# A change to a kernel

A Trainium2 kernel in Tile. Each change is traced through the code before it is run; then its result is given, and at the end why.

## The inputs

From the reference program:

~~~python
kernel_name = 'mk_conv_seq_d2_conv_nchw256_82dc86'
~~~

The reference program's inputs, by name, type and shape:

~~~text
x: float32 [2, 256, 64, 64]
L0_conv_conv_w: float32 [64, 256, 3, 3]
L0_conv_conv_b: float32 [64]
L0_conv_bn_gamma: float32 [64]
L0_conv_bn_beta: float32 [64]
L0_conv_bn_mean: float32 [64]
L0_conv_bn_var: float32 [64]
L0_conv_prelu_w: float32 [1]
L1_conv_g_w: float32 [128, 256]
L1_conv_g_b: float32 [128]
L1_conv_theta_w: float32 [128, 256]
L1_conv_theta_b: float32 [128]
L1_conv_phi_w: float32 [128, 256]
L1_conv_phi_b: float32 [128]
L1_conv_wf_w: float32 [1, 256]
L1_conv_wf_b: float32 [1]
L1_conv_wz_w: float32 [256, 128]
L1_conv_wz_b: float32 [256]
L1_conv_bn_gamma: float32 [256]
L1_conv_bn_beta: float32 [256]
L1_conv_bn_mean: float32 [256]
L1_conv_bn_var: float32 [256]
~~~

## The kernel

This version passes the check below. Parts that the changes do not touch are left out, as marked.

~~~python
from contextlib import ExitStack
import concourse.bass as bass
from concourse import mybir
from concourse.bass import ds, ts
from concourse.masks import make_identity
from concourse._compat import with_exitstack
F32 = mybir.dt.float32
BF16 = mybir.dt.bfloat16
I32 = mybir.dt.int32
U32 = mybir.dt.uint32
I16 = mybir.dt.int16
AF = mybir.ActivationFunctionType
ALU = mybir.AluOpType
AX = mybir.AxisListType
PSUM = bass.MemoryType.PSUM
DRAM = bass.MemoryType.DRAM
P = 128
HW = 64
N = HW * HW
CB = 512
NCB = N // CB
NT = N // P
CT = 2
CR = 64
CI = 128
G = 2
EPS = 1e-5
HALVINGS = 26
# ... lines 29 to 40 stand in the diff
    nc = tc.nc
    with ExitStack() as keep:
        flag = keep.enter_context(tc.tile_pool(name="flag", bufs=1))
        rows_i = flag.tile([1, 1], I32, name="rows_i")
        sparse_path(tc, a, out, rows_i)
        n = nc.values_load(
            rows_i[0:1, 0:1],
            min_val=0,
            max_val=1 << 16,
# ... lines 50 to 56 left out
class Beside:
    def __init__(self):
        self.pieces, self.now = [], 0.0
    def add(self, at, piece):
        self.pieces.append((at + self.now, piece))
        self.pieces.sort(key=lambda p: p[0])
    def step(self, dt):
        self.now += dt
        while self.pieces and self.pieces[0][0] <= self.now:
            self.pieces.pop(0)[1]()
    def rest(self):
        while self.pieces:
            self.pieces.pop(0)[1]()
@with_exitstack
def sparse_path(ctx: ExitStack, tc, a, out, rows_i):
    nc = tc.nc
    x = a["x"]
    B = x.shape[0]
    const = ctx.enter_context(tc.tile_pool(name="const", bufs=1))
    xpool = ctx.enter_context(tc.tile_pool(name="xpool", bufs=1))
    one = ctx.enter_context(tc.tile_pool(name="one", bufs=1))
    room = ctx.enter_context(tc.tile_pool(name="room", bufs=1))
    work = ctx.enter_context(tc.tile_pool(name="work", bufs=2))
    small = ctx.enter_context(tc.tile_pool(name="small", bufs=1))
    dram = ctx.enter_context(tc.tile_pool(name="dram", bufs=1, space=DRAM))
# ... lines 82 to 92 stand in the diff
        xv = x[b].rearrange("(k p) n -> p k n", p=P)
        for r0, r1 in PARTS:
            for kc in range(CT):
                cols = ds(r0 * HW, (r1 - r0) * HW)
                nc.sync.dma_start(out=x_sb[:, kc, cols], in_=xv[:, kc, cols])
        xs.append(x_sb)
    v1 = const.tile([P, 5, CT], F32, name="v1")
    nc.sync.dma_start(out=v1, in_=a["vec1"])
    vci = const.tile([P, 5], F32, name="vci")
    nc.sync.dma_start(out=vci, in_=a["vec_ci"])
    gw_sb = const.tile([P, CT, CG], F32, name="gw_sb")
    nc.sync.dma_start(out=gw_sb[:, :, 0:CI], in_=a["g_wt"].rearrange("(k p) o -> p k o", p=P))
    gb_sb = const.tile([P, CG], F32, name="gb_sb")
    nc.sync.dma_start(out=gb_sb[:, 0:CI], in_=a["g_b"].to_broadcast((P, CI)))
    wz_sb = const.tile([P, CT * P], F32, name="wz_sb")
    nc.sync.dma_start(out=wz_sb, in_=a["wz_wt"])
    tp = room.tile([P, 3, CT * P], F32, name="tp", tag="S6")
# ... lines 110 to 112 left out
    s1 = const.tile([P, CT], F32, name="s1")
    b1 = const.tile([P, CT], F32, name="b1")
    wb = tp[:, 2].rearrange("p (d o) -> p d o", d=2)
    wc = small.tile([P, CT, CI], F32, name="wc", tag="wc")
    def weights():
        nc.vector.tensor_scalar_add(s1, v1[:, 4, :], EPS)
        nc.scalar.activation(s1, s1, AF.Sqrt)
        nc.vector.reciprocal(s1, s1)
        nc.vector.tensor_mul(s1, s1, v1[:, 1, :])
        nc.vector.tensor_sub(b1, v1[:, 0, :], v1[:, 3, :])
        nc.vector.tensor_mul(b1, b1, s1)
        nc.vector.tensor_add(b1, b1, v1[:, 2, :])
        for d in range(2):
            nc.vector.tensor_copy(wb[:, d], vci[:, 2 + d : 3 + d].to_broadcast([P, CI]))
        for kc in range(CT):
            nc.vector.tensor_copy(wc[:, kc], b1[:, kc : kc + 1].to_broadcast([P, CI]))
    def weight_products():
        pw = ps_av.tile([P, 2, CT + 1], F32, name="pw", tag="av")
        for kc in range(CT):
            nc.tensor.matmul(pw[:, 0, kc : kc + 1], lhsT=ph_sb[:, ts(kc, P)], rhs=vci[:, 3:4], start=True, stop=True)
# ... lines 133 to 139 stand in the diff
        pc = ps_av.tile([P, CG], F32, name="pc", tag="av")
        for kc in range(CT):
            nc.tensor.matmul(pc, lhsT=wc[:, kc], rhs=gw_sb[:, kc], start=(kc == 0), stop=(kc == CT - 1))
# ... lines 143 to 149 stand in the diff
            u, v = us[:, 0, kc], us[:, 1, kc]
            nc.vector.tensor_add(v, w5[:, kc, :, 0], w5[:, kc, :, 2])
            nc.vector.tensor_add(u, v, w5[:, kc, :, 1])
            nc.vector.tensor_sub(v, v, w5[:, kc, :, 1])
        nc.vector.tensor_scalar_mul(us, us, 0.5)
    def taps(j, kc, dy):
        return us[:, j - 1, kc, dy] if j in (1, 2) else w5[:, kc, dy, j - j // 2]
    def combine(b, vs, part, engine, edge, between=lambda: None):
        r0, r1 = PARTS[part]
        xe = xs[b].rearrange("p k (h w d) -> p k h w d", w=HH, d=2)[:, :, r0:r1]
        x0, x1 = xe[:, :, :, :, 0], xe[:, :, :, :, 1]
        v = [t[:, :, r0:r1] for t in vs]
# ... lines 162 to 176 left out
    def pairs(b):
        return [room.tile([P, CT, HW, HH], F32, name=f"v{j}_{b}", tag=f"S{j}") for j in range(4)]
    def conv(b, vs, beside, ahead):
        e = room.tile([P, NCB, CB], F32, name=f"e_{b}", tag=f"S{4 + b}")
        R = CB // HW
        for jp in range(NCB // 2):
            ahead(jp)
            ps = ps_sim.tile([P, 4, R * HH], F32, name=f"cv_{b}_{jp}", tag="sim")
            for j in (0, 3, 1, 2):
                for i, (dy, kc) in enumerate((dy, kc) for dy in (1, 0, 2) for kc in range(CT)):
                    for h in range(2):
                        r = R * (2 * jp + h)
                        r0, r1 = max(r, 1 - dy), min(r + R, HW + 1 - dy)
                        nc.tensor.matmul(
                            ps[ts(h, CR), j, (r0 - r) * HH : (r1 - r) * HH],
                            lhsT=taps(j, kc, dy),
                            rhs=vs[j][:, kc, r0 + dy - 1 : r1 + dy - 1],
# ... lines 194 to 196 left out
                    beside.step(0.44)
            c = work.tile([P, 2, R * HH], F32, name=f"c_{b}_{jp}", tag="wa")
            nc.scalar.activation(c[:, 0], ps[:, 1], AF.Identity, bias=b0, scale=s0)
            nc.scalar.activation(c[:, 1], ps[:, 2], AF.Identity, scale=s0)
            y = work.tile([P, R * HH, 2], F32, name=f"y_{b}_{jp}", tag="wb")
# ... lines 202 to 206 left out
            t = work.tile([P, CB], F32, name=f"t_{b}_{jp}", tag="wa")
# ... lines 208 to 212 left out
    def thresholds(b, e, beside):
# ... lines 214 to 217 left out
            ps = ps_sim.tile([P, 2, 4, P], F32, name=f"tr_{b}_{jp}", tag="sim")
# ... lines 219 to 223 left out
            es = work.tile([P, 2, 4, CR], F32, name=f"es_{b}_{jp}", tag="wa")
# ... lines 225 to 227 left out
            sq = work.tile([P, 2, 4, CR], F32, name=f"sq_{b}_{jp}", tag="wb")
# ... lines 229 to 235 left out
        lim = small.tile([P, NT], F32, name=f"lim_{b}", tag="lim", bufs=2)
# ... lines 237 to 239 left out
        ps = ps_sim.tile([P, UN], F32, name=f"{name}_{b}_{q}", tag="sim")
# ... lines 241 to 263 left out
        nc.vector.tensor_tensor(tot, tot, lim.rearrange(two, d=2)[:, :, 0], ALU.is_le)
# ... lines 265 to 272 left out
    def listed(b, et, flag, got, beside, where):
        d = {}
        def counts():
            pp = ps_av.tile([P, 3, P], F32, name=f"pp_{b}", tag="av")
            nc.tensor.matmul(pp[:, 0, 0:NT], lhsT=tri, rhs=flag, start=True, stop=True)
            nc.tensor.matmul(pp[:, 1, 0:NT], lhsT=onesq, rhs=flag, start=True, stop=True)
            nc.tensor.transpose(pp[0:NT, 2], flag, ident)
            run = small.tile([P, NT], F32, name=f"run_{b}", tag="run")
            nc.vector.tensor_tensor_scan(run, onesq[:, 0:NT], pp[:, 1, 0:NT], 0.0, ALU.mult, ALU.add)
            nc.vector.tensor_scalar(left[:, b, 0:1], run[:, NT - 1 : NT], float(KB * P), None, ALU.is_gt)
            pos = small.tile([P, NT], F32, name=f"pos_{b}", tag="pos")
            nc.vector.tensor_sub(pos, run, pp[:, 1, 0:NT])
            nc.vector.tensor_add(pos, pos, pp[:, 0, 0:NT])
            keep = small.tile([NT, P], BF16, name=f"keep_{b}", tag="keep")
            nc.vector.tensor_scalar(keep, pp[0:NT, 2], -1.0, 2.0, ALU.mult, ALU.add)
            hi = small.tile([P, NT], F32, name=f"hi_{b}", tag="hi")
            nc.vector.tensor_scalar(hi, pos, float(P), None, ALU.is_ge)
            for k in range(2, KB):
                nc.vector.scalar_tensor_tensor(hi, pos, float(k * P), hi, ALU.is_ge, ALU.add)
            lo = small.tile([P, NT], F32, name=f"lo_{b}", tag="lo")
            nc.vector.scalar_tensor_tensor(lo, hi, -float(P), pos, ALU.mult, ALU.add)
            off = small.tile([P, NT], F32, name=f"off_{b}", tag="off")
            nc.vector.tensor_scalar(off, flag, -float(2 * N), float(2 * N), ALU.mult, ALU.add)
            nc.vector.tensor_add(lo, lo, off)
            om = room.tile([P, 2, N], BF16, name=f"om_{b}", tag="S6")
            ohl = om[:, 0].rearrange("p (t q) -> p t q", q=P)
            nc.vector.tensor_tensor(
                ohl,
                iota[:, None, :].to_broadcast([P, NT, P]),
                lo[:, :, None].to_broadcast([P, NT, P]),
                ALU.is_equal,
            )
            ohh = small.tile([P, NT, KB], F32, name=f"ohh_{b}", tag="ohh")
            nc.vector.tensor_tensor(
                ohh,
                iota[:, None, 0:KB].to_broadcast([P, NT, KB]),
                hi[:, :, None].to_broadcast([P, NT, KB]),
                ALU.is_equal,
            )
            val = small.tile([P, NT, 3, KB], BF16, name=f"val_{b}", tag="val")
            nc.vector.tensor_mul(val[:, :, 0], ohh, iota[:, 0:NT, None].to_broadcast([P, NT, KB]))
            nc.vector.tensor_scalar(val[:, :, 1], ohh, lane, None, ALU.mult)
            nc.vector.tensor_copy(val[:, :, 2], ohh)
            d.update(ohl=ohl, val=val, keep=keep, mask=om[:, 1])
        def keeping():
            kd = dram.tile([1, N], BF16, name=f"kd_{b}")
            nc.sync.dma_start(out=kd.rearrange("o (t p) -> (o t) p", p=P), in_=d["keep"])
            mask = d["mask"]
            nc.sync.dma_start(out=mask, in_=kd.to_broadcast((P, N)))
            got["mask"] = mask
        def numbers():
            ohl, val = d["ohl"], d["val"]
            pj = ps_av.tile([P, 3, KB], F32, name=f"pj_{b}", tag="av")
            for t in range(NT):
                nc.tensor.matmul(pj, lhsT=ohl[:, t], rhs=val[:, t], start=(t == 0), stop=(t == NT - 1))
            lst = small.tile([P, 3, KB], F32, name=f"lst_{b}", tag="lst")
            nc.vector.tensor_copy(lst, pj)
            row = small.tile([P, KB], F32, name=f"row_{b}", tag="row")
# ... lines 331 to 337 stand in the diff
                nc.gpsimd.indirect_dma_start(out=eb[:, k, 0], out_offset=None, in_=et, in_offset=at)
            for k in range(KB):
                at = bass.IndirectOffsetOnAxis(ap=idx[:, k : k + 1], axis=0)
                nc.gpsimd.indirect_dma_start(
                    out=xb[:, k],
                    out_offset=None,
                    in_=a["xt"].rearrange("b n c -> (b n) c"),
                    in_offset=at,
                    element_offset=b * N * CT * P,
                )
            d.update(lst=lst, xb=xb, eb=eb)
            keeping()
        def columns():
            xb, eb = d["xb"], d["eb"]
            nc.scalar.copy(eb[:, :, 1], eb[:, :, 0])
            pe = ps_av.tile([P, KB, P], F32, name=f"pe_{b}", tag="av")
            for k in range(KB):
                nc.tensor.transpose(pe[:, k], eb[:, k].rearrange("p d c -> p (d c)"), ident)
            ec = one.tile([P, KB, P], F32, name=f"ec_{b}", tag="ec")
            nc.scalar.copy(ec, pe)
            for k in range(KB):
                nc.scalar.mul(xb[:, k], xb[:, k], d["lst"][:, 2, k : k + 1])
            got.update(xb=xb, ec=ec)
        beside.add(where, counts)
        beside.add(where + 11.0, numbers)
        beside.add(where + 28.0, columns)
    def doubled(b, got, beside, at, gap):
        def part(ct, q):
            held = small.tile([P, 1], F32, name=f"held_{b}_{ct}_{q}", tag="held")
            nc.gpsimd.tensor_copy(held, beside.mark)
            xq = xs[b][:, ct, ts(q, UN)]
            nc.gpsimd.tensor_tensor(out=xq, in0=xq, in1=got["mask"][:, ts(q, UN)], op=ALU.mult)
        for q in range(NU):
            for ct in range(CT):
                beside.add(at + (CT * q + ct) * gap, lambda ct=ct, q=q: part(ct, q))
    def rows(b, e, got, beside, pace):
        mq = one.tile([P, KB, NU * 8], F32, name=f"mq_{b}", tag="mq")
        m8 = small.tile([P, KB, 8], F32, name=f"m8_{b}", tag="m8")
        zs = [room.tile([P, N], F32, name=f"z_{b}_{k}", tag=f"S{k}") for k in range(KB)]
        got.update(zs=zs)
        nbs = {}
        def one_unit(k, q):
            ps = unit(b, e, f"rw{k}", lambda h: got["ec"][ts(h, CR), k], q)
            nc.scalar.copy(zs[k][:, ts(q, UN)], ps)
            nc.vector.max(mq[:, k, ts(q, 8)], zs[k][:, ts(q, UN)])
        def threshold(k):
            nc.vector.max(m8[:, k], mq[:, k])
            z8 = small.tile([P, 8], F32, name=f"z8_{b}_{k}", tag="z8", bufs=2)
# ... lines 386 to 389 left out
            tau = small.tile([P, 1], F32, name=f"tau_{b}_{k}", tag="tau", bufs=2)
            nc.vector.tensor_reduce(tau, cs, AX.X, ALU.max)
            nc.vector.tensor_tensor(left[:, b, 1 + k : 2 + k], z8[:, 7:8], tau, ALU.is_gt)
            nb = small.tile([P, 1], F32, name=f"nb_{b}_{k}", tag="nb", bufs=4)
            nc.vector.scalar_tensor_tensor(nb, tau, -1.0, m8[:, k, 0:1], ALU.mult, ALU.subtract)
            nbs[k] = nb
        def relu(k, q):
            z = zs[k][:, ts(q, UN)]
            if q % 2 == 0:
                nc.scalar.activation(z, z, AF.Relu, bias=nbs[k])
            else:
                nc.vector.tensor_scalar(z, z, nbs[k], 0.0, ALU.add, ALU.max)
        for k in range(KB):
            for q in range(NU):
                beside.add((k * NU + q) * pace, lambda k=k, q=q: one_unit(k, q))
            beside.add((k + 1) * NU * pace, lambda k=k: threshold(k))
            for q in range(NU):
                beside.add(((k + 1) * NU + q) * pace + 0.3, lambda k=k, q=q: relu(k, q))
    def attend(b, got, beside):
        xb, zs = got["xb"], got["zs"]
        for j in range(NCB):
            ps = ps_sim.tile([P, CT, CB], F32, name=f"av_{b}_{j}", tag="sim")
            for ct in range(CT):
                for k in range(KB):
                    nc.tensor.matmul(
                        ps[:, ct],
                        lhsT=xb[:, k, ts(ct, P)],
                        rhs=zs[k][:, ts(j, CB)],
                        start=(k == 0),
                        stop=(k == KB - 1),
                    )
                beside.step(3.6)
            for ct in range(CT):
                dst = xs[b][:, ct, ts(j, CB)]
                nc.vector.scalar_tensor_tensor(dst, ps[:, ct], b1[:, ct : ct + 1], dst, ALU.add, ALU.add)
            beside.mark = dst[:, 0:1]
    def project(b, ga, m0, m1):
        ps = ps_av.tile([P, 3, CG], F32, name=f"g_{b}_{m0}", tag="av")
        for m in range(m0, m1):
            for kc in range(CT):
                nc.tensor.matmul(
                    ps[:, m - m0],
                    lhsT=xs[b][:, kc, ts(m, P)],
                    rhs=gw_sb[:, kc, :],
                    start=(kc == 0),
                    stop=(kc == CT - 1),
                )
# ... lines 437 to 628 stand in the diff
                for h in range(2):
                    nc.tensor.matmul(
# ... lines 631 to 646 stand in the diff
        nc.gpsimd.tensor_scalar_mul(out, x, f)
    got = [{}, {}]
    beside = Beside()
    v = pairs(0)
    combine(0, v, 0, nc.vector, on_dve, tap_sums)
    s0 = const.tile([P, 1], F32, name="s0")
    b0 = const.tile([P, 1], F32, name="b0")
    nc.vector.tensor_scalar_add(s0, v0[:, 4:5], EPS)
    nc.scalar.activation(s0, s0, AF.Sqrt)
# ... lines 656 to 664 left out
    ident = const.tile([P, P], F32, name="ident")
    make_identity(nc, ident)
    onesq = const.tile([P, P], F32, name="onesq")
    nc.vector.memset(onesq, 1.0)
    tri = const.tile([P, P], F32, name="tri")
    nc.gpsimd.affine_select(
        out=tri, in_=onesq, pattern=[[1, P]], compare_op=ALU.is_gt, fill=0.0, base=0, channel_multiplier=-1
    )
    def counted(name, n, by_partition):
        t = const.tile([P, n], I32, name=f"{name}_i")
# ... lines 675 to 682 left out
    lane = as_f32("lane", counted("lane", 1, True), 1)
    low = const.tile([P, P], F32, name="low")
    nc.gpsimd.affine_select(
        out=low, in_=onesq, pattern=[[-1, P]], compare_op=ALU.is_gt, fill=0.0, base=0, channel_multiplier=1
# ... lines 687 to 690 left out
    left = const.tile([P, B, 1 + KB], F32, name="left")
    last = len(PARTS) - 1
    e0 = conv(0, v, beside, lambda jp: combine(0, v, jp + 1, nc.vector, on_dve) if 0 < jp < last else None)
    beside.rest()
    v = pairs(1)
    t0 = thresholds(0, e0, beside)
    nc.gpsimd.tensor_copy(small.tile([P, 1], F32, name="held", tag="held"), t0[3][:, 0:1])
# ... lines 698 to 702 left out
    flag = survey(0, e0, *t0[1:], beside)
    listed(0, t0[0], flag, got[0], beside, 3.0)
    e1 = conv(1, v, beside, lambda jp: None)
    beside.rest()
    rows(0, e0, got[0], beside, 3.6)
    doubled(0, got[0], beside, 25.0, 8.0)
    t1 = thresholds(1, e1, beside)
    flag = survey(1, e1, *t1[1:], beside)
    beside.rest()
    listed(1, t1[0], flag, got[1], beside, 3.0)
    doubled(1, got[1], beside, 28.0, 6.0)
# ... lines 714 to 729 stand in the diff
        pf, lhsT=onesq[:, 0:1], rhs=left.rearrange("p b k -> p (b k)"), start=True, stop=True
    )
    rows_f = small.tile([1, 1], F32, name="rows_f", tag="rows")
    nc.vector.tensor_reduce(rows_f, pf, AX.X, ALU.add)
    nc.vector.tensor_copy(rows_i, rows_f)
@with_exitstack
def dense_path(
    ctx: ExitStack,
    tc,
    x: bass.AP,
    conv_w: bass.AP,
    vec0: bass.AP,
    g_wt: bass.AP,
    g_b: bass.AP,
    theta_w: bass.AP,
    phi_w: bass.AP,
    vec_ci: bass.AP,
    wz_wt: bass.AP,
    vec1: bass.AP,
    out: bass.AP,
):
    nc = tc.nc
    B = x.shape[0]
    const = ctx.enter_context(tc.tile_pool(name="const", bufs=1))
    xpool = ctx.enter_context(tc.tile_pool(name="xpool", bufs=2))
    one = ctx.enter_context(tc.tile_pool(name="one", bufs=1))
    big = ctx.enter_context(tc.tile_pool(name="big", bufs=4))
    work = ctx.enter_context(tc.tile_pool(name="work", bufs=2))
    small = ctx.enter_context(tc.tile_pool(name="small", bufs=3))
    ps_sim = ctx.enter_context(tc.tile_pool(name="ps_sim", bufs=2, space=PSUM))
    ps_av = ctx.enter_context(tc.tile_pool(name="ps_av", bufs=3, space=PSUM))
    ps_fl = ctx.enter_context(tc.tile_pool(name="ps_fl", bufs=1, space=PSUM))
    w_sb = const.tile([P, CT, 9, 2, CR], F32, name="w_sb")
    for kc in range(CT):
        for d in range(2):
            nc.gpsimd.dma_start(out=w_sb[:, kc, :, d, :], in_=conv_w[ts(kc, P)])
# ... lines 766 to 771 left out
    gw_sb = const.tile([P, CT, CI + 1], F32, name="gw_sb")
    nc.gpsimd.dma_start(out=gw_sb[:, :, 0:CI], in_=g_wt.rearrange("(k p) o -> p k o", p=P))
    gb_sb = const.tile([P, CI + 1], F32, name="gb_sb")
    nc.gpsimd.dma_start(out=gb_sb[:, 0:CI], in_=g_b.to_broadcast((P, CI)))
# ... lines 776 to 779 left out
    wz_sb = const.tile([P, CT * P], F32, name="wz_sb")
# ... lines 781 to 789 left out
    ident = const.tile([P, P], F32, name="ident")
# ... lines 791 to 806 left out
    s1 = const.tile([P, CT], F32, name="s1")
# ... lines 808 to 819 left out
    wa = const.tile([P, CT, P], F32, name="wa")
    for kc in range(CT):
        pw = ps_av.tile([P, CB], F32, name=f"pw_{kc}", tag="av")
        nc.tensor.matmul(pw[:, 0:P], lhsT=th_sb[:, ts(kc, P)], rhs=wtb, start=True, stop=True)
        nc.vector.tensor_copy(wa[:, kc, :], pw[:, 0:P])
        pp = ps_av.tile([P, CB], F32, name=f"pp_{kc}", tag="av")
# ... lines 826 to 831 left out
    def conv(b):
        x4 = xs[b].rearrange("p k (h w) -> p k h w", w=HW)
        e = one.tile([P, N], F32, name=f"e_{b}", tag="e")
        R = CB // HW
        taps = [(1, 1)] + [(dy, dx) for dy in range(3) for dx in range(3) if (dy, dx) != (1, 1)]
        for j in range(NCB):
            ps = ps_av.tile([P, CB], F32, name=f"cv_{b}_{j}", tag="av")
            p3 = ps.rearrange("p (h w) -> p h w", w=HW)
            steps = [(kc, dy, dx) for dy, dx in taps for kc in range(CT)]
            for i, (kc, dy, dx) in enumerate(steps):
                r0, r1 = max(R * j, 1 - dy), min(R * j + R, HW + 1 - dy)
                c0, c1 = max(0, 1 - dx), min(HW, HW + 1 - dx)
# ... lines 844 to 850 left out
            y = work.tile([P, CB], F32, name=f"y_{b}_{j}", tag="wa")
            nc.scalar.activation(y, ps, AF.Identity, bias=b0, scale=s0)
            t = work.tile([P, CB], F32, name=f"t_{b}_{j}", tag="wb")
# ... lines 854 to 859 left out
            ps = ps_av.tile([P, 2, CT, P], F32, name=f"tr_{b}_{i}", tag="av")
# ... lines 861 to 871 left out
            ps = ps_sim.tile([P, 2 * CB], F32, name=f"si_{b}_{i}_{q}", tag="sim")
# ... lines 873 to 911 left out
    def search(b, g, z, ntau):
# ... lines 913 to 918 left out
        def tangent(at, root, f, tag):
            nat = small.tile([P, G], F32, name=f"nat{tag}_{b}_{g}", tag="nat", bufs=1)
            cnt = small.tile([P, G], F32, name=f"cnt{tag}_{b}_{g}", tag="cnt", bufs=1)
# ... lines 922 to 945 left out
    def attend(b, xT, g, p, steps):
        for c in steps:
            ct, j = c % CT, c // CT
            ps = ps_av.tile([P, CB], F32, name=f"av_{b}_{g}_{c}", tag="av")
# ... lines 950 to 957 left out
            dst = xs[b][:, ct, ts(j, CB)]
# ... lines 959 to 987 left out
    def layer1(b):
        x_sb = xs[b]
        ov = out[b].rearrange("(k p) n -> p k n", p=P)
        ga = one.tile([P, NT, CI + 1], F32, name=f"ga_{b}", tag="xT")
        ab = one.tile([P, N], F32, name=f"ab_{b}", tag="e")
        for j in range(NCB):
            ps = ps_av.tile([P, CB], F32, name=f"a_{b}_{j}", tag="av")
# ... lines 995 to 1000 left out
            ps = ps_av.tile([P, CB], F32, name=f"g_{b}_{m}", tag="av")
# ... lines 1002 to 1010 left out
        QB = 2 * CB
        for q in range(N // QB):
            py = ps_sim.tile([P, QB], F32, name=f"py_{b}_{q}", tag="sim")
# ... lines 1014 to 1029 left out
            for h in range(2):
                yT = work.tile([P, CB], F32, name=f"yT_{b}_{q}_{h}", tag="wa")
                nc.scalar.activation(yT, py[:, ts(h, CB)], AF.Identity, scale=1.0 / N)
                for ct in range(CT):
                    pz = ps_av.tile([P, CB], F32, name=f"pz_{b}_{q}_{h}_{ct}", tag="av")
                    nc.tensor.matmul(pz, lhsT=wz_sb[:, ts(ct, P)], rhs=yT, start=True, stop=True)
                    w = work.tile([P, CB], F32, name=f"w_{b}_{q}_{h}_{ct}", tag="wb")
# ... lines 1037 to 1039 left out
                    cols = ds(q * QB + h * CB, CB)
# ... lines 1041 to 1045 left out
def kernel(**inputs):
# ... lines 1047 to 1051 left out
    Bn, C, H, W = a["x"].shape
# ... lines 1053 to 1082 left out
~~~

## The check

Each version is built for the chip and then run in the instruction-level simulator with its race detector on. The run must end, and the outputs must be finite and agree with the reference within bounds. A version can fail by a data race, a semaphore race, a deadlock, NaN or inf, wrong values, a read of memory that it has not written, or a refusal by the build. The simulator fills memory that was never written with NaN and refuses most reads of bytes that still belong to an earlier tile. Tile gives a tile its slot at its first write; tiles of one tag take their slots in the order in which the code first writes them, while other ready work may be reordered; a deadlock over slots is found when the kernel is built.

## Change 1, to the kernel above

~~~diff
--- before.py
+++ after.py
@@ -29,12 +29,14 @@
 KB = 4
 UN = 2 * CB
 NU = N // UN
+TINY = 2.0**-60
+STEEP = 2.0**40
 SLACK = 2.0**-8
 SLACK_REL = 2.0**-14
-CG = CI + 2
+CG = CI + 3
 CS = 2 * CI + 1
-TW = N // P
-TH = TW // 2
+TH = 16
+NR = 16
 HH = HW // 2
 PARTS = [(0, 17), (17, 33), (33, 49), (49, 64)]
 def both_layers(tc, a, out):
@@ -82,11 +84,13 @@
     ps_sim = ctx.enter_context(tc.tile_pool(name="ps_sim", bufs=3, space=PSUM))
     ps_av = ctx.enter_context(tc.tile_pool(name="ps_av", bufs=2, space=PSUM))
     ctx.enter_context(tc.manual_schedule())
-    w_sb = const.tile([P, CT, 9, CR], F32, name="w_sb")
+    wu = one.tile([P, CT * 15, CR], F32, name="wu", tag="wu")
+    w_sb = wu[:, 0 : CT * 9].rearrange("p (k t) o -> p k t o", k=CT)
     for kc in range(CT):
         nc.scalar.dma_start(out=w_sb[:, kc], in_=a["conv_w"][ts(kc, P)])
     v0 = const.tile([P, 6], F32, name="v0")
     nc.scalar.dma_start(out=v0, in_=a["vec0"])
+    xbs = one.tile([P, B, KB, CT * P], F32, name="xbs", tag="xb")
     xs = []
     for b in range(B):
         x_sb = xpool.tile([P, CT, N], F32, name=f"x_{b}")
@@ -133,7 +137,9 @@
             nc.tensor.matmul(pw[:, 1, kc : kc + 1], lhsT=th_sb[:, ts(kc, P)], rhs=vci[:, 2:3], start=True, stop=True)
         nc.tensor.matmul(pw[:, 0, CT : CT + 1], lhsT=wb[:, 0], rhs=vci[:, 0:1], start=True, stop=False)
         nc.tensor.matmul(pw[:, 0, CT : CT + 1], lhsT=wb[:, 1], rhs=vci[:, 1:2], start=False, stop=True)
-        nc.vector.tensor_copy(gw_sb[:, :, CI:CG], pw[:, :, 0:CT].rearrange("p d k -> p k d"))
+        nc.vector.tensor_copy(gw_sb[:, :, CI], pw[:, 0, 0:CT])
+        nc.vector.tensor_copy(gw_sb[:, :, CI + 1], pw[:, 0, 0:CT])
+        nc.vector.tensor_copy(gw_sb[:, :, CI + 2], pw[:, 1, 0:CT])
         nc.vector.tensor_add(gb_sb[:, CI : CI + 1], pw[:, 0, CT : CT + 1], vci[:, 4:5])
         nc.vector.memset(gb_sb[:, CI + 1 : CG], 0.0)
     def weight_biases():
@@ -143,7 +149,7 @@
         nc.vector.tensor_sub(gb_sb, gb_sb, pc)
     def slot(j, h):
         return j // 2 if j % 2 == h else NCB // 2 + j // 2
-    us = const.tile([P, 2, CT, 3, CR], F32, name="us")
+    us = wu[:, CT * 9 :].rearrange("p (d k y) o -> p d k y o", d=2, k=CT)
     w5 = w_sb.rearrange("p k (y x) o -> p k y x o", x=3)
     def tap_sums():
         for kc in range(CT):
@@ -331,7 +337,7 @@
             nc.vector.scalar_tensor_tensor(row, lst[:, 0], float(P), lst[:, 1], ALU.mult, ALU.add)
             idx = small.tile([P, KB], U32, name=f"idx_{b}", tag="idx")
             nc.vector.tensor_copy(idx, row)
-            xb = one.tile([P, KB, CT * P], F32, name=f"xb_{b}")
+            xb = xbs[:, b]
             eb = work.tile([P, KB, 2, CR], F32, name=f"eb_{b}", tag="wb")
             for k in range(KB):
                 at = bass.IndirectOffsetOnAxis(ap=idx[:, k : k + 1], axis=0)
@@ -437,192 +443,196 @@
         nc.vector.tensor_add(
             ga[:, m0:m1], ps[:, 0 : m1 - m0], gb_sb[:, None, :].to_broadcast([P, m1 - m0, CG])
         )
-    def spread(b, ga, c, dst, t0, nt):
-        pt = ps_av.tile([P, P], F32, name=f"pt_{b}_{c}_{t0}", tag="av")
-        nc.tensor.transpose(pt[0:nt], ga[:, t0 : t0 + nt, c], ident)
-        row = small.tile([NT, P], F32, name=f"row{c}_{b}_{t0}", tag="rowt", bufs=2)
+    def spread(name, column, dst, t0, nt):
+        pt = ps_av.tile([P, P], F32, name=f"pt_{name}_{t0}", tag="av")
+        nc.tensor.transpose(pt[0:nt], column[:, t0 : t0 + nt], ident)
+        row = work.tile([NT, P], F32, name=f"row_{name}_{t0}", tag="wb")
         nc.scalar.copy(row[0:nt], pt[0:nt])
-        rd = dram.tile([1, nt * P], F32, name=f"rd{c}_{b}_{t0}")
+        rd = dram.tile([1, nt * P], F32, name=f"rd_{name}_{t0}")
         nc.sync.dma_start(out=rd.rearrange("o (t p) -> (o t) p", p=P), in_=row[0:nt])
         nc.sync.dma_start(out=dst[:, ds(t0 * P, nt * P)], in_=rd.to_broadcast((P, nt * P)))
-    def finish(b, cols, source, beside, at, gap):
+    def finish(b, cols, scaled, beside, at, gap):
         ov = out[b].rearrange("(k p) n -> p k n", p=P)
         d = {}
-        def scaled():
+        def source():
             d["yT"] = work.tile([P, CB], F32, name=f"yT_{b}_{cols.start}", tag="wa")
-            nc.scalar.activation(d["yT"], source(), AF.Identity, scale=1.0 / N)
+            scaled(d["yT"])
         def product():
+            d["pz"] = ps_sim.tile([P, CT, CB], F32, name=f"pz_{b}_{cols.start}", tag="sim")
             for ct in range(CT):
-                d[ct] = ps_av.tile([P, CB], F32, name=f"pz_{b}_{ct}_{cols.start}", tag="av")
-                nc.tensor.matmul(d[ct], lhsT=wz_sb[:, ts(ct, P)], rhs=d["yT"], start=True, stop=True)
+                nc.tensor.matmul(d["pz"][:, ct], lhsT=wz_sb[:, ts(ct, P)], rhs=d["yT"], start=True, stop=True)
         def summed():
             for ct in range(CT):
                 xc = xs[b][:, ct, cols]
-                nc.vector.scalar_tensor_tensor(xc, d[ct], s1[:, ct : ct + 1], xc, ALU.mult, ALU.add)
+                nc.vector.scalar_tensor_tensor(xc, d["pz"][:, ct], s1[:, ct : ct + 1], xc, ALU.mult, ALU.add)
                 nc.sync.dma_start(out=ov[:, ct, cols], in_=xc)
-        beside.add(at, scaled)
+        beside.add(at, source)
         beside.add(at + gap, product)
         beside.add(at + 2.0 * gap, summed)
-    def by_rank(b, ga, beside):
-        d = {}
-        def start():
-            d["bb"] = room.tile([P, N], F32, name=f"bb_{b}", tag="S4")
-            spread(b, ga, CI, d["bb"], 0, NT)
-            d["na"] = small.tile([P, NT], F32, name=f"na_{b}", tag="na")
-            nc.vector.tensor_scalar_mul(d["na"], ga[:, :, CI + 1], -1.0)
-            d["junk"] = room.tile([P, N], F32, name=f"junk_{b}", tag="S5")
-            d["cnt"] = small.tile([P, NT, 3], F32, name=f"cnt_{b}", tag="cnt")
-            nc.vector.memset(d["cnt"][:, 0], 0.0)
-            d["rank"] = small.tile([P, NT], U32, name=f"rank_{b}", tag="rank")
-            d["sg"] = dram.tile([N, CI + 1], F32, name=f"sg_{b}")
-            d["tb"] = dram.tile([N + 1, CS], F32, name=f"tb_{b}")
-            zero = small.tile([1, CS], F32, name=f"zero_{b}", tag="zero")
+    class Ranked:
+        def __init__(self, b, ga, R, at):
+            self.b, self.ga, self.R, self.at = b, ga, R, at
+            self.key = ga[:, 0:R, CI + 1]
+        def keys(self):
+            b, R, ga = self.b, self.R, self.ga
+            t = small.tile([P, 4, R], F32, name=f"keys_{b}", tag=f"keys{b}")
+            bs = ga[:, 0:R, CI]
+            nc.vector.tensor_mul(t[:, 0], bs, bs)
+            nc.vector.tensor_scalar(t[:, 0], t[:, 0], TINY * TINY, 2.0 * TINY, ALU.is_lt, ALU.mult)
+            nc.vector.tensor_add(t[:, 0], t[:, 0], bs)
+            for d, bits in ((1, 3), (2, 1), (3, 2)):
+                nc.vector.tensor_scalar(
+                    t[:, d].bitcast(I32), t[:, 0].bitcast(I32), -4, bits, ALU.bitwise_and, ALU.bitwise_or
+                )
+            nc.vector.tensor_copy(self.key, t[:, 3])
+            self.bound = small.tile([P, 2, R], F32, name=f"bound_{b}", tag=f"bound{b}")
+            nc.vector.tensor_tensor(self.bound[:, 0], t[:, 1], t[:, 2], ALU.min)
+            nc.vector.tensor_tensor(self.bound[:, 1], t[:, 1], t[:, 2], ALU.max)
+            nc.vector.tensor_scalar_mul(self.bound, self.bound, -STEEP)
+            self.kb = self.at("kb", [P, R * P], F32)
+            spread(f"k{b}", self.key, self.kb, 0, R)
+            self.junk = self.at("junk", [P, 2, R * P], BF16)
+            self.cnt = small.tile([P, R, 3], F32, name=f"cnt_{b}", tag=f"cnt{b}")
+            nc.vector.memset(self.cnt[:, 0, 0:1], 0.0)
+            self.rank = small.tile([P, R], U32, name=f"rank_{b}", tag=f"rank{b}")
+            self.sg = dram.tile([R * P, CI + 2], F32, name=f"sg_{b}")
+            self.tb = dram.tile([R * P + 1, CS], F32, name=f"tb_{b}")
+            zero = work.tile([1, CS], F32, name=f"zero_{b}", tag="wb")
             nc.gpsimd.memset(zero, 0.0)
-            nc.sync.dma_start(out=d["tb"][0:1], in_=zero)
-        def rank(t):
-            bb, junk, cnt = d["bb"], d["junk"], d["cnt"]
-            bt = ga[:, t, CI : CI + 1]
-            if t > 0:
-                nc.vector.tensor_scalar(
-                    junk[:, 0 : t * P], bb[:, 0 : t * P], bt, None, ALU.is_ge, ALU.add, accum_out=cnt[:, t, 0:1]
-                )
-            nc.vector.tensor_scalar(
-                junk[:, t * P : N], bb[:, t * P : N], bt, None, ALU.is_gt, ALU.add, accum_out=cnt[:, t, 1:2]
-            )
-            nc.vector.scalar_tensor_tensor(
-                junk[:, ts(t, P)], bb[:, ts(t, P)], bt, low, ALU.is_equal, ALU.mult, accum_out=cnt[:, t, 2:3]
-            )
-            rk = small.tile([P, 1], F32, name=f"rk_{b}_{t}", tag="rk", bufs=2)
-            nc.vector.tensor_reduce(rk, cnt[:, t], AX.X, ALU.add)
-            nc.vector.tensor_copy(d["rank"][:, t : t + 1], rk)
-            nc.gpsimd.indirect_dma_start(
-                out=d["sg"],
-                out_offset=bass.IndirectOffsetOnAxis(ap=d["rank"][:, t : t + 1], axis=0),
-                in_=ga[:, t, 0 : CI + 1],
-                in_offset=None,
-            )
-        def sorted_in():
-            sv = d["sg"].rearrange("(p t) c -> p t c", p=P)
-            d["tab"] = [room.tile([P, TH, CS], F32, name=f"tab_{b}_{h}", tag=f"S{4 + 2 * h}") for h in range(2)]
-            for h in range(2):
-                nc.sync.dma_start(out=d["tab"][h][:, :, 0 : CI + 1], in_=sv[:, ts(h, TH)])
-            nxt = small.tile([P, 1], F32, name=f"nxt_{b}", tag="nxt")
-            nc.vector.memset(nxt, -3.0e38)
-            nc.sync.dma_start(out=nxt[0 : P - 1], in_=sv[1:P, 0, CI : CI + 1])
-            d["nxt"] = nxt
-        def spread_a():
-            d["ab"] = room.tile([P, N], F32, name=f"ab_{b}", tag="S3")
-            spread(b, ga, CI + 1, d["ab"], 0, NT)
-        def products(h):
-            tab = d["tab"][h]
+            nc.sync.dma_start(out=self.tb[0:1], in_=zero)
+            self.a = small.tile([P, 2, NT], F32, name=f"a_{b}", tag=f"a{b}")
+        def turn(self):
+            nc.vector.tensor_copy(self.a[:, 0], self.ga[:, :, CI + 2])
+            nc.vector.tensor_scalar_mul(self.a[:, 1], self.a[:, 0], -1.0)
+        def above(self, t, on_act):
+            kb, cnt = self.kb, self.cnt
+            n = self.R * P
+            for d, (c0, c1) in enumerate(((0, t * P), (t * P, n))):
+                if c0 == c1:
+                    continue
+                if on_act:
+                    nc.scalar.activation(
+                        self.junk[:, 0, c0:c1], kb[:, c0:c1], AF.Sign, scale=STEEP,
+                        bias=self.bound[:, d, t : t + 1], accum_out=cnt[:, t, d : d + 1],
+                    )
+                else:
+                    nc.vector.tensor_scalar(
+                        self.junk[:, 1, c0:c1], kb[:, c0:c1], self.key[:, t : t + 1], None,
+                        (ALU.is_ge, ALU.is_gt)[d], ALU.add, accum_out=cnt[:, t, d : d + 1],
+                    )
+        def place(self, t, nt, on_act):
+            b, cnt = self.b, self.cnt
+            for u in range(t, t + nt):
+                nc.vector.scalar_tensor_tensor(
+                    self.junk[:, 1, ts(u, P)], self.kb[:, ts(u, P)], self.key[:, u : u + 1], low,
+                    ALU.is_equal, ALU.mult, accum_out=cnt[:, u, 2:3],
+                )
+            rk = small.tile([P, nt], F32, name=f"rk_{b}_{t}", tag="rk", bufs=2)
+            nc.vector.tensor_reduce(rk, cnt[:, t : t + nt, 0:2], AX.X, ALU.add)
+            if on_act:
+                nc.vector.tensor_scalar(rk, rk, 0.5, 0.5 * self.R * P, ALU.mult, ALU.add)
+            nc.vector.tensor_tensor(self.rank[:, t : t + nt], rk, cnt[:, t : t + nt, 2], ALU.add)
+            for u in range(t, t + nt):
+                nc.gpsimd.indirect_dma_start(
+                    out=self.sg,
+                    out_offset=bass.IndirectOffsetOnAxis(ap=self.rank[:, u : u + 1], axis=0),
+                    in_=self.ga[:, u, 0 : CI + 2],
+                    in_offset=None,
+                )
+        def load(self):
+            b, R = self.b, self.R
+            sv = self.sg.rearrange("(p t) c -> p t c", p=P)
+            self.tab = [self.at(f"tab{h}", [P, TH, CS], F32) for h in range(R // TH)]
+            for h in range(R // TH):
+                nc.sync.dma_start(out=self.tab[h][:, :, 0 : CI + 2], in_=sv[:, ts(h, TH)])
+            self.nxt = small.tile([P, 1], F32, name=f"nxt_{b}", tag="nxt")
+            nc.vector.memset(self.nxt, -3.0e38)
+            nc.sync.dma_start(out=self.nxt[0 : P - 1], in_=sv[1:P, 0, CI + 1 : CI + 2])
+        def products(self, h):
+            b, R, tab = self.b, self.R, self.tab[h]
             if h == 0:
-                d["kr"] = small.tile([P, TW + 2], F32, name=f"kr_{b}", tag="kr")
-                nc.vector.memset(d["kr"][:, TW : TW + 1], 1.0)
-                nc.vector.tensor_scalar_mul(d["kr"][:, TW + 1 : TW + 2], lane, float(TW))
-            nc.vector.tensor_copy(d["kr"][:, ts(h, TH)], tab[:, :, CI])
+                self.kr = small.tile([P, R + 2], F32, name=f"kr_{b}", tag=f"kr{b}")
+                nc.vector.memset(self.kr[:, R : R + 1], 1.0)
+                nc.vector.tensor_scalar_mul(self.kr[:, R + 1 : R + 2], lane, float(R))
+            nc.vector.tensor_copy(self.kr[:, ts(h, TH)], tab[:, :, CI + 1])
             nc.vector.tensor_mul(
                 tab[:, :, CI + 1 : CS], tab[:, :, 0:CI], tab[:, :, CI : CI + 1].to_broadcast([P, TH, CI])
             )
-        def at(t):
-            return d["tab"][t // TH][:, t % TH]
-        def sums(t0, t1):
+        def sums(self, t0, t1):
+            at = lambda t: self.tab[t // TH][:, t % TH]
             for t in range(max(1, t0), t1):
                 nc.vector.tensor_add(at(t), at(t), at(t - 1))
-        def before():
-            d["po"] = ps_av.tile([P, CB], F32, name=f"po_{b}", tag="av")
-            nc.tensor.matmul(d["po"][:, 0:CS], lhsT=tri, rhs=at(TW - 1), start=True, stop=True)
-            tv = d["tb"][1 : N + 1].rearrange("(p t) c -> p t c", p=P)
-            for h in range(2):
+        def before(self):
+            R = self.R
+            po = ps_av.tile([P, CB], F32, name=f"po_{self.b}", tag="av")
+            nc.tensor.matmul(po[:, 0:CS], lhsT=tri, rhs=self.tab[-1][:, TH - 1], start=True, stop=True)
+            tv = self.tb[1 : R * P + 1].rearrange("(p t) c -> p t c", p=P)
+            for h in range(R // TH):
                 nc.vector.tensor_add(
-                    d["tab"][h], d["tab"][h], d["po"][:, None, 0:CS].to_broadcast([P, TH, CS])
-                )
-                nc.sync.dma_start(out=tv[:, ts(h, TH)], in_=d["tab"][h])
-        def segments():
-            oh = room.tile([P, N], F32, name=f"oh_{b}", tag="S5")
-            lim = small.tile([P, 2], F32, name=f"lims_{b}", tag="lims")
-            nc.vector.tensor_scalar_mul(lim[:, 0:1], d["kr"][:, 0:1], -1.0)
-            nc.vector.tensor_scalar_mul(lim[:, 1:2], d["nxt"], -1.0)
-            nc.vector.tensor_scalar(oh, d["ab"], lim[:, 0:1], None, ALU.is_gt)
-            nc.vector.scalar_tensor_tensor(oh, d["ab"], lim[:, 1:2], oh, ALU.is_le, ALU.mult)
-            d["oh"] = oh
-            d["k"] = small.tile([P, NT], U32, name=f"k_{b}", tag="k")
-        def places(i):
-            pk = ps_av.tile([P, 8, TW + 2], F32, name=f"pk_{b}_{i}", tag="av")
-            for t in range(8):
-                nc.tensor.matmul(
-                    pk[:, t], lhsT=d["oh"][:, ts(8 * i + t, P)], rhs=d["kr"], start=True, stop=True
-                )
-            above = work.tile([P, 8, TW], F32, name=f"above_{b}_{i}", tag="wa")
-            nc.vector.tensor_tensor(
-                above, pk[:, :, 0:TW], d["na"][:, ts(i, 8), None].to_broadcast([P, 8, TW]), ALU.is_gt
+                    self.tab[h], self.tab[h], po[:, None, 0:CS].to_broadcast([P, TH, CS])
+                )
+                nc.sync.dma_start(out=tv[:, ts(h, TH)], in_=self.tab[h])
+        def limits(self):
+            self.lim = small.tile([P, 2], F32, name=f"lims_{self.b}", tag=f"lims{self.b}")
+            nc.vector.tensor_scalar_mul(self.lim[:, 0:1], self.kr[:, 0:1], -1.0)
+            nc.vector.tensor_scalar_mul(self.lim[:, 1:2], self.nxt, -1.0)
+            self.k = small.tile([P, NT], U32, name=f"k_{self.b}", tag=f"k{self.b}")
+        def segments(self, i, ab):
+            self.oh = work.tile([P, CB], F32, name=f"oh_{self.b}_{i}", tag="wb")
+            nc.vector.tensor_scalar(self.oh, ab[:, ts(i, CB)], self.lim[:, 0:1], None, ALU.is_gt)
+            nc.vector.scalar_tensor_tensor(
+                self.oh, ab[:, ts(i, CB)], self.lim[:, 1:2], self.oh, ALU.is_le, ALU.mult
             )
-            kf = small.tile([P, 8], F32, name=f"kf_{b}_{i}", tag="kf")
+        def places(self, i):
+            b, R = self.b, self.R
+            self.pk = ps_av.tile([P, 4, R + 2], F32, name=f"pk_{b}_{i}", tag="av")
+            for t in range(4):
+                nc.tensor.matmul(self.pk[:, t], lhsT=self.oh[:, ts(t, P)], rhs=self.kr, start=True, stop=True)
+        def counts(self, i):
+            b, R, pk = self.b, self.R, self.pk
+            above = small.tile([P, 4, R], F32, name=f"above_{b}_{i}", tag="ohh")
+            na = self.a[:, 1, ts(i, 4), None].to_broadcast([P, 4, R])
+            nc.vector.tensor_tensor(above, pk[:, :, 0:R], na, ALU.is_gt)
+            kf = small.tile([P, 4], F32, name=f"kf_{b}_{i}", tag="kf", bufs=2)
             nc.vector.tensor_reduce(kf, above, AX.X, ALU.add)
-            nc.vector.tensor_mul(kf, kf, pk[:, :, TW])
-            nc.vector.tensor_tensor(d["k"][:, ts(i, 8)], kf, pk[:, :, TW + 1], ALU.add)
-        def fetch(t):
+            nc.vector.tensor_mul(kf, kf, pk[:, :, R])
+            nc.vector.tensor_tensor(self.k[:, ts(i, 4)], kf, pk[:, :, R + 1], ALU.add)
+        def fetch(self, t):
             if t == 0:
-                d["r"] = room.tile([P, TH, CS], F32, name=f"r_{b}", tag="S5")
+                self.r = self.at("r", [P, TH, CS], F32)
             nc.gpsimd.indirect_dma_start(
-                out=d["r"][:, t % TH],
+                out=self.r[:, t % TH],
                 out_offset=None,
-                in_=d["tb"],
-                in_offset=bass.IndirectOffsetOnAxis(ap=d["k"][:, t : t + 1], axis=0),
+                in_=self.tb,
+                in_offset=bass.IndirectOffsetOnAxis(ap=self.k[:, t : t + 1], axis=0),
             )
-        def taken(i, at, gap):
+        def taken(self, i, beside, at, gap, rest=None):
+            b, r, d = self.b, self.r, {}
             def lines():
                 for t in range(4 * i, 4 * i + 4):
-                    r = d["r"][:, t % TH]
+                    rt = r[:, t % TH]
                     nc.vector.scalar_tensor_tensor(
-                        r[:, 0:CI], r[:, 0:CI], acol[:, t : t + 1], r[:, CI + 1 : CS], ALU.mult, ALU.add
+                        rt[:, 0:CI], rt[:, 0:CI], self.a[:, 0, t : t + 1], rt[:, CI + 1 : CS], ALU.mult, ALU.add
                     )
             def turned():
-                d[i] = ps_av.tile([P, 4, P], F32, name=f"py_{b}_{i}", tag="av")
+                d["ps"] = ps_av.tile([P, 4, P], F32, name=f"yr_{b}_{i}", tag="av")
                 for t in range(4 * i, 4 * i + 4):
-                    nc.tensor.transpose(d[i][:, t % 4], d["r"][:, t % TH, 0:CI], ident)
+                    nc.tensor.transpose(d["ps"][:, t % 4], r[:, t % TH, 0:CI], ident)
+                for t in range(4 * i + TH, 4 * i + TH + 4 if i < 4 else 0):
+                    self.fetch(t)
+            def scaled(yT):
+                ps = d["ps"].rearrange("p t c -> p (t c)")
+                if rest is None:
+                    nc.scalar.activation(yT, ps, AF.Identity, scale=1.0 / N)
+                else:
+                    nc.vector.scalar_tensor_tensor(yT, ps, 1.0 / N, rest(i), ALU.mult, ALU.add)
             beside.add(at, lines)
             beside.add(at + gap, turned)
-            finish(b, ds(i * CB, CB), lambda: d[i].rearrange("p t c -> p (t c)"), beside, at + 2.0 * gap, gap)
-        acol = small.tile([P, NT], F32, name=f"acol_{b}", tag="acol")
-        early = 7
-        beside.add(3.6, start)
-        beside.add(4.0, lambda: nc.vector.tensor_copy(acol, ga[:, :, CI + 1]))
-        for t in range(early):
-            beside.add(15.0 + 5.9 * t, lambda t=t: rank(t))
-        t1 = 61.0 + 18.0
-        beside.add(t1, spread_a)
-        for t in range(early, NT):
-            beside.add(t1 + 5.4 * (t - early), lambda t=t: rank(t))
-        t1 += 5.4 * (NT - early) + 2.0
-        beside.add(t1, sorted_in)
-        beside.add(t1 + 9.0, lambda: products(0))
-        beside.add(t1 + 12.0, lambda: products(1))
-        beside.add(t1 + 15.0, segments)
-        for i in range(8):
-            beside.add(t1 + 17.0 + 0.8 * i, lambda i=i: sums(4 * i, 4 * i + 4))
-        for i in range(4):
-            beside.add(t1 + 27.0 + 2.5 * i, lambda i=i: places(i))
-        beside.add(t1 + 28.0, before)
-        t1 += 40.0
-        for t in range(TH):
-            beside.add(t1, lambda t=t: fetch(t))
-        for i in range(8):
-            beside.add(t1 + 8.0 + 5.0 * i, lambda i=i, t1=t1: taken(i, 0.0, 2.5))
-            if i < 4:
-                for t in range(4):
-                    beside.add(t1 + 13.0 + 5.0 * i, lambda t=TH + 4 * i + t: fetch(t))
-    def by_pairs(b, ga, beside):
-        ab = room.tile([P, N], F32, name=f"ab_{b}", tag="S1")
-        for i in range(NU):
-            for m in range(8 * i, 8 * i + 8, 3):
-                project(b, ga, m, min(m + 3, 8 * i + 8))
-                beside.step(1.5)
-            if i > 0:
-                spread(b, ga, CI + 1, ab, 8 * (i - 1), 8)
-        f = room.tile([P, 4, UN], F32, name=f"f_{b}", tag="S2")
+            finish(b, ds(i * CB, CB), scaled, beside, at + 2.0 * gap, gap)
+    def by_pairs(ab, ga, f, rest, beside):
         for q in range(NU):
-            py = ps_sim.tile([P, UN], F32, name=f"py_{b}_{q}", tag="sim")
-            for m in range(NT):
+            py = ps_sim.tile([P, UN], F32, name=f"py_{q}", tag="sim")
+            for m in range(NR, NT):
                 nc.scalar.activation(
                     f[:, m % 4, :], ab[:, ts(q, UN)], AF.Relu, bias=ga[:, m, CI : CI + 1]
                 )
@@ -631,16 +641,11 @@
                         py[:, ts(h, CB)],
                         lhsT=ga[:, m, 0:CI],
                         rhs=f[:, m % 4, ts(h, CB)],
-                        start=(m == 0),
+                        start=(m == NR),
                         stop=(m == NT - 1),
                     )
-                if q == 0 and m == 3:
-                    spread(b, ga, CI + 1, ab, 8 * (NU - 1), 8)
                 beside.step(1.75)
-            for h in range(2):
-                finish(
-                    b, ds(q * UN + h * CB, CB), lambda h=h, py=py: py[:, ts(h, CB)], beside, 5.0 + 12.0 * h, 3.5
-                )
+            nc.scalar.activation(rest()[:, ts(q, UN)], py, AF.Identity, scale=1.0 / N)
     def on_dve(out, x, f):
         nc.vector.tensor_scalar_mul(out, x, f)
     def on_pool(out, x, f):
@@ -714,16 +719,94 @@
     attend(0, got[0], beside)
     beside.rest()
     rows(1, e1, got[1], beside, 1.6)
+    rooms = [
+        {"kb": "S4", "tab0": "S4", "tab1": "S6", "r": "S3", "junk": "S5"},
+        {"kb": "wu", "tab0": "S4", "r": "S6", "junk": "xb"},
+    ]
+    def at(b):
+        def tile(name, shape, dtype):
+            tag = rooms[b][name]
+            return (room if tag[0] == "S" else one).tile(shape, dtype, name=f"{name}_{b}", tag=tag)
+        return tile
     ga0 = room.tile([P, NT, CG], F32, name="ga_0", tag="S6")
+    r0 = Ranked(0, ga0, NT, at(0))
     for m in range(0, NT, 3):
         beside.step(2.4)
         project(0, ga0, m, min(m + 3, NT))
     beside.rest()
-    by_rank(0, ga0, beside)
+    def ranks(r, t0, pace, kinds):
+        t, now = 0, [t0, t0]
+        for on_act in kinds:
+            def go(t=t, on_act=on_act):
+                for u in (t, t + 1):
+                    r.above(u, on_act)
+            beside.add(now[on_act], go)
+            now[on_act] += 2 * pace[on_act]
+            beside.add(now[on_act], lambda t=t, on_act=on_act: r.place(t, 2, on_act))
+            t += 2
+        return max(now)
+    ab = [None, None]
+    def spread_a(b, ga, tag, tiles):
+        if ab[b] is None:
+            ab[b] = room.tile([P, N], F32, name=f"ab_{b}", tag=tag)
+        spread(f"a{b}", ga[:, :, CI + 2], ab[b], *tiles)
+    def chain(r, b, t, places_first, rest=None):
+        H = r.R // TH
+        beside.add(t, r.load)
+        t += 9.0
+        for h in range(H):
+            beside.add(t + 2.5 * h, lambda h=h: r.products(h))
+        t += 2.5 * H
+        beside.add(t, r.limits)
+        def summing(t):
+            for i in range(r.R // 4):
+                beside.add(t + 1.8 * i, lambda i=i: r.sums(4 * i, 4 * i + 4))
+            t += 1.8 * (r.R // 4) + 1.0
+            beside.add(t, r.before)
+            return t + 5.0 * H
+        def placing(t):
+            for i in range(8):
+                beside.add(t + 2.0 * i, lambda i=i: r.segments(i, ab[b]))
+                beside.add(t + 2.0 * i + 1.8, lambda i=i: r.places(i))
+                beside.add(t + 2.0 * i + 3.6, lambda i=i: r.counts(i))
+            return t + 17.0
+        t += 0.2
+        t = summing(placing(t)) + 8.0 if places_first else placing(summing(t))
+        for i in range(4):
+            for u in range(4 * i, 4 * i + 4):
+                beside.add(t + 4.0 * i, lambda u=u: r.fetch(u))
+        t += 10.0
+        for i in range(8):
+            beside.add(t + 4.5 * i, lambda i=i, t=t: r.taken(i, beside, 0.0, 2.5, rest))
+    D, A = False, True
+    beside.add(1.0, r0.keys)
+    beside.add(1.2, r0.turn)
+    end = ranks(r0, 12.0, {D: 6.0, A: 4.0}, [A, D, A, A, D, A, D, A, A, D, A, D, A, A, D, A])
+    beside.add(62.0, lambda: spread_a(0, ga0, "S3", (0, NT)))
+    chain(r0, 0, max(end, 62.0 + 26.0), False)
     beside.step(0.0)
     attend(1, got[1], beside)
     ga1 = room.tile([P, NT, CG], F32, name="ga_1", tag="S0")
-    by_pairs(1, ga1, beside)
+    r1 = Ranked(1, ga1, NR, at(1))
+    for m in range(0, NT, 3):
+        project(1, ga1, m, min(m + 3, NT))
+        beside.step(2.6)
+        for i in range(1, NU):
+            if 8 * i <= m < 8 * i + 3:
+                spread_a(1, ga1, "S1", (8 * (i - 1), 8))
+        if NR + 2 <= m < NR + 5:
+            r1.keys()
+    spread_a(1, ga1, "S1", (8 * (NU - 1), 8))
+    beside.add(0.5, r1.turn)
+    f = room.tile([P, 4, UN], F32, name="f", tag="S2")
+    rests = []
+    def rest():
+        if not rests:
+            rests.append(room.tile([P, N], F32, name="rest", tag="S5"))
+        return rests[0]
+    end = ranks(r1, 10.0, {D: 4.0, A: 4.0}, [D, A] * (NR // 4))
+    chain(r1, 1, end, False, lambda i: rest()[:, ts(i, CB)])
+    by_pairs(ab[1], ga1, f, rest, beside)
     beside.rest()
     pf = ps_av.tile([1, B * (1 + KB)], F32, name="pf", tag="av")
     nc.tensor.matmul(
~~~

### Trace

1. Hunks in order.
 - Constants: TINY, STEEP, CG = 131, TH = 16, NR = 16; TW goes.
 - `wu` (tag "wu", [P,30,64]) holds `w_sb`; `xbs` (tag "xb", [P,2,4,256]) holds both `xb`.
 - `gw_sb` columns CI, CI+1 (both phi) and CI+2 (theta); `us` becomes `wu[:, 18:30]`.
 - `xb = xbs[:, b]`.
 - `spread` takes a column and uses tag "wb"; `finish` puts `pz` in ps_sim; `by_rank` becomes `Ranked`; `by_pairs` covers m = 16..31 and writes `rest`.
 - The driver gets rooms, `ranks`, `chain`, and a split of sample 1.

2. Views. 2*9 = 18 entries for `w_sb`, 2*2*3 = 12 for `us`, 30 in all. `kb_1` is 16*128*4 = 8192 B in the slot of `wu` (7680 B). The last reader of `wu` is `conv(1)`, long before. `junk_1` is 2*2048*2 = 8192 B, as is `xbs`; its first write is in `ranks(r1...)`, after `attend(1, ...)` has issued all reads of `xb`.

3. Columns. `memset(gb_sb[:, CI + 1 : CG], 0.0)` covers 129 and 130. `project` needs 3*131*4 = 1572 B, below a 2048 B bank. Column CI+1 of tiles 0..R-1 is replaced by `tensor_copy(self.key, t[:, 3])`, while `by_pairs` takes its bias from CI. `sg` has 130 columns; `kr` copies CI+1 before the product overwrites 129..256, which is 128 columns. Consistent.

4. Do the two ways of counting give one permutation? Keys end in bits 2, bounds in 1 and 3. An equal key lies above `min` (+1, the `is_ge` part) and below `max` (-1, the `is_gt` part). Distinct keys differ by 4 in their bits, so they fall on the same side of both bounds. Scaling by 2^40 is exact, and the Trainium skill gives the ScalarE affine as one fused multiply-add, so no difference becomes zero. With no zero signs, 0.5*S + 0.5*R*P is the number above. At t = 0, d = 0 is skipped and `cnt[:, 0, 0:1]` is memset. Ties inside a tile come from `low`. Ranks are unique, and k is at most R*P, inside the R*P+1 rows of `tb`. Magnitudes below 2^-60 are shifted to about 2^-59, so negation and masking stay away from zero.

5. Is the bitwise `tensor_scalar` legal? Both ops are bitwise, and input and output are I32 views. The skill's raw-bit mode takes an immediate as a raw pattern; how the builder encodes -4 is not shown. A small risk stays open. `accum_out` on ACT goes to F32 cells.

6. Timeline from the start of r0. `kinds` has 10 A and 6 D: A ends at 12+80 = 92, D at 84. Load at 92, products 101 and 103.5, limits 106, `before` at 121.6, placing 131.6 to about 149.2, fetch from 148.6, `taken` i at 158.6+4.5i. The last `place` and `load` both fall at 92; the sort is stable and `place` was added first, so `ga_0` is read before `tab1_0` takes S6. `attend(1)` steps 16*3.6 = 57.6, the projections 11*2.6 to 86.2, `by_pairs` 64*1.75 to 198.2.

7. S3: does `ab_0` come while `z_1_3` is still needed? It is added at 62.0, above 57.6, so it pops in the projection loop after all matmuls of `attend(1)` are issued. `r_0` takes S3 from 148.6. Its first fetches share that time with late placing: `segments(7)` is at 131.6+14 = 145.6, the last read of `ab_0`. Closed.

8. Sample 1 runs from 86.2. Ranks end at 42, so load is at 128.2, after `tab0_0` in S4 was last read at 121.6. `before` is at 148.1, placing from 153.1 to about 170.7, `r_1` in S6 at 170.1 (last `tab1_0` use 121.6), `taken` i at 180.1+4.5i. `rest` takes S5 at 114.2; `junk_0` ended by 92. Keys run once, at m = 18, with tiles 0..20 projected. `spread_a` runs at m = 9, 18, 24 and after the loop, each over projected tiles. `turn` follows `keys`, which makes `self.a`.

9. Is `rest` written before it is read? q = 0, 1, 2 are written at 114.2, 142.2, 170.2, and the first `source` is after 185. Quarter 3 is written when `by_pairs` ends; i = 6 is due at 207.1 and pops only in `beside.rest()`. Ordered.

10. "av", 2 slots. `pk` lives from +1.8 to +3.6, the next begins at +3.8, so one per chain. `pk_0` with `po_1` makes two, `pk_1` with `yr_0` two, `yr_0` with `yr_1` two. `pk_1` ends at 170.7, before `yr_1` at about 183. No third.

11. "sim", 3 slots. While stepping, `py`, one `pz_0` and one `pz_1` make three, since `taken` pops are at least 3.5 apart and `pz` lives 2.5. In the final drain `now` stays 198.2. i = 4 (198.1) has just popped: turned 200.7, source 203.2, product 205.7, summed 208.2. i = 5 (202.6) adds the same times, so `yr` 4 and 5 are both live (two) and `yT` 4 and 5 are both live in "wa" (two). i = 6 (207.1) then runs up to its product before summed 4: `pz` 4, 5, 6 are three, with `py` already read, and `pz_0` of i = 7 summed near 201. Then the sums run. Exactly full, no cycle.

12. `taken` refill: `range(4 * i + TH, 4 * i + TH + 4 if i < 4 else 0)` gives 16..19 at i = 0 and nothing from i = 4. Each refill follows the transposes of the same r cells, which Tile orders. `oh_i` is consumed by `places(i)` at +1.8, before `segments(i+1)` at +2.0; `counts(i)` reads `self.pk` before it is replaced.

13. Space. Room tags: S0 +128, S3 +64, S5 -64, S6 +128; `wu` +512 over the two old tiles. In `small`, `rowt` (1024) and `zero` (1028) and others, about 3 KB, leave, and per-sample tiles of about 3 KB come. Net below 1 KiB; the total cannot be formed from the printed lines. PSUM stays 3*2+2 = 8 banks.

14. Algebra. `rest` is already scaled by 1/N, and `scaled` adds `ps/N` with one PSUM input. Tiles 0..15 go through the table, 16..31 through pairs; `start=(m == NR)` opens the group. The key's rounding only moves terms that are near zero in the relu.

15. Weighing. No ordering or slot fault was found. The riskiest access is the third `pz` in the drain, closed by ps_sim `bufs=3` with `py` already evacuated. Left over are the integer immediates and the unseen space total. The forecast is a pass.

Verdict before the run: it passes the check (chance of passing: 77 in 100).

### Result

The version passed the check.

## Why change 1 passed

A near version deadlocked:

~~~text
DeadlockException: Deadlock detected!
Tile yT_1_1024_4242 (needed by I-4243, InstTensorScalarPtr from kernel.py::624) is waiting for a slot of tag 'wa' of pool 'work' (bufs=2); all of that tag's slots are held by yT_0_3072_4196, yT_1_512_4194.
Tile pz_1_1_512_4231 (needed by I-4232, InstMatmult from kernel.py::463) is waiting for a slot of tag 'av' of pool 'ps_av' (bufs=2); all of that tag's slots are held by pz_1_0_512_4229, yr_1_2_4217.
If the tiles on a line above must be live at the same time, raise bufs= for their tag or give some of them another tag.
  line 1161, in kernel: with tile.TileContext(nc) as tc:
~~~

From that version to this one (the hunks that bear on the fault; 4 others are left out):

~~~diff
--- before.py
+++ after.py
@@ -459,11 +459,11 @@
             scaled(d["yT"])
         def product():
+            d["pz"] = ps_sim.tile([P, CT, CB], F32, name=f"pz_{b}_{cols.start}", tag="sim")
             for ct in range(CT):
-                d[ct] = ps_av.tile([P, CB], F32, name=f"pz_{b}_{ct}_{cols.start}", tag="av")
-                nc.tensor.matmul(d[ct], lhsT=wz_sb[:, ts(ct, P)], rhs=d["yT"], start=True, stop=True)
+                nc.tensor.matmul(d["pz"][:, ct], lhsT=wz_sb[:, ts(ct, P)], rhs=d["yT"], start=True, stop=True)
         def summed():
             for ct in range(CT):
                 xc = xs[b][:, ct, cols]
-                nc.vector.scalar_tensor_tensor(xc, d[ct], s1[:, ct : ct + 1], xc, ALU.mult, ALU.add)
+                nc.vector.scalar_tensor_tensor(xc, d["pz"][:, ct], s1[:, ct : ct + 1], xc, ALU.mult, ALU.add)
                 nc.sync.dma_start(out=ov[:, ct, cols], in_=xc)
         beside.add(at, source)
~~~

The easiest place to break is the overlap of the two `taken` chains, where `finish` and `turned` compete for PSUM. Here `product` makes one `pz` tile with tag "sim", so "av" holds only `yr` tiles there.

The near version took two "av" tiles per `product`. The times below are computed from the present code, since the other hunks of that version are not printed. On the `beside` clock, counted from the start of `r0`, sample 0's i = 6 and sample 1's i = 1 both pop at 185.95, so `yT_0_3072` and `yT_1_512`, due at 190.95, fill "wa". Sample 1's i = 2 pops at 189.45, so the write of `yr_1_2` is due at 191.95, before the products due at 193.45, and its read is due only at 194.45. Each piece is issued at the first step at or after its due time, in due order.

The message shows the cycle. `pz_1_1_512` waits for "av", held by `pz_1_0_512` and `yr_1_2`. The read of `yr_1_2` writes `yT_1_1024`, which waits for "wa", and `yT_1_512` stays there until `pz_1_1_512` is computed. `pz_1_0_512` is read only in `summed`, which the code writes after that read of `yr_1_2`, and the product that reads `yT_0_3072` comes after `pz_1_1_512`, so neither frees a slot. The rule, two live tiles per tag with `bufs=2`, comes from the message.

Now the products due at 193.45 use "sim": `py`, `pz_0_3072` and `pz_1_512`, three tiles in three slots. "av" holds `yr_1_2` and then `yr_0_7`, two at most.

The trace in hindsight. The forecast was right. Steps 10 and 11 decided it, counting "av" and "sim" through both chains, and "av", "sim" and "wa" in the final drain. The recount agrees: 92, 131.6, 148.6, 158.6, 86.2, 180.1 and 198.2 hold, and in the drain `pz` 4, 5 and 6 fill "sim" exactly. Step 11 does not spell out the meeting at 193.45, but its bound of `py` plus one `pz` per sample covers it. Step 5 left the encoding of the immediate -4 open and step 13 the SBUF total; the build and run settle both for the checker. Nothing was run on a chip.

To carry over. When two delayed pipelines share small tile tags, list the live tiles of each tag at every moment the chains coincide, and again in the final drain where the clock stops. Look for a reader that must first get a slot of another full tag.
